# A change to a kernel

A Trainium2 kernel in raw Bass. Each change is traced through the code before it is run; then its result is given, and at the end why.

## The inputs

From the reference program:

~~~python
kernel_name = 'mk_gps_d2_gnn_r32_6c3144'
~~~

The reference program's inputs, by name, type and shape:

~~~text
x: float32 [3125, 256]
src: int32 [50000]
dst: int32 [50000]
edge_weight: float32 [50000]
L0_gnn_Ws: float32 [4, 256, 64]
L0_gnn_bs: float32 [4, 64]
L0_gnn_aw: float32 [4, 129]
L0_gnn_ab: float32 [4]
L0_mix_W_qkv: float32 [256, 768]
L0_mix_b_qkv: float32 [768]
L0_mix_W_out: float32 [256, 256]
L0_mix_b_out: float32 [256]
L0_ffn_gate_w: float32 [256, 16]
L0_ffn_gate_b: float32 [16]
L0_ffn_w1: float32 [16, 256, 512]
L0_ffn_b1: float32 [16, 512]
L0_ffn_w2: float32 [16, 512, 256]
L0_ffn_b2: float32 [16, 256]
L0_ffn_gamma: float32 [256]
L0_ffn_beta: float32 [256]
L1_gnn_W: float32 [256, 256]
L1_gnn_att_src: float32 [4, 64]
L1_gnn_att_dst: float32 [4, 64]
L1_gnn_bias: float32 [256]
L1_mix_w_norm1: float32 [256]
L1_mix_w_qkv: float32 [256, 768]
L1_mix_w_out: float32 [256, 256]
L1_mix_b_out: float32 [256]
L1_mix_w_norm2: float32 [256]
L1_ffn_Wr: float32 [256, 8]
L1_ffn_br: float32 [8]
L1_ffn_W1: float32 [8, 256, 512]
L1_ffn_b1: float32 [8, 512]
L1_ffn_W2: float32 [8, 512, 256]
L1_ffn_b2: float32 [8, 256]
L1_ffn_gamma: float32 [256]
L1_ffn_beta: float32 [256]
~~~

## The kernel

This version passes the check below. Parts that the changes do not touch are left out, as marked.

~~~python
from contextlib import ExitStack
import concourse.bass as bass
from concourse import mybir
F32 = mybir.dt.float32
I32 = mybir.dt.int32
U32 = mybir.dt.uint32
BF16 = mybir.dt.bfloat16
ALU = mybir.AluOpType
ACT = mybir.ActivationFunctionType
AX = mybir.AxisListType.X
P = 128
NN = 3125
NP = 125
TN = 25
D = 256
DC = D // P
H = 4
HD = D // H
NE = 50000
EC = -(-NE // P)
ELAST = NE - (P - 1) * EC
EVEN = 112
NARROW = 48
SLOT_GROUPS = (slice(0, NARROW), slice(NARROW, EC))
# ... lines 25 to 30 left out
G1_BINS = -(-NN // B1)
G1_N = (NE + G1_BINS * (P - 1)) // P
# ... lines 33 to 37 left out
R1 = 4
# ... lines 39 to 51 left out
TOPK = 2
X_N = (NN * TOPK + E0 * (P - 1)) // P
# ... lines 54 to 59 left out
class Order:
    def __init__(self, eng, sem):
        self.eng, self.sem, self.n, self.off = eng, sem, 0, None
    def done(self, ins):
        ins.then_inc(self.sem, 1)
        self.n += 1
        return ins
    def value(self):
        return self.n if self.off is None else self.off + self.n
    def settle(self):
        self.eng.wait_ge(self.sem, self.value())
    def settle_alone(self):
        wait_alone(self.eng, self.sem, self.value())
    def enter(self, i, per):
        self.start, self.per, self.off = self.n, per, i * per
    def leave(self, count):
        assert self.n - self.start == self.per, (self.n - self.start, self.per)
        self.n, self.off = self.start + self.per * count, None
def wait_alone(eng, sem, value):
    eng.wait_ge(sem, value)
    eng.nop(nofuse=True)
def spread(ap, *shape):
    return ap.to_broadcast(list(shape))
def rank_count_bins(o, bins, cnt, junk, iota, b, n):
    o.settle_alone()
    for j in range(n):
        o.done(o.eng.tensor_scalar(junk[:, j], bins, iota[0:bins.shape[0], bass.ds(b + j, 1)], 0.0, ALU.is_equal, ALU.add,
                                   accum_out=cnt[:, bass.ds(b + j, 1)]))
def rank_bases(o, first, total, prefix, groups, start, one, size, nbins):
    o.done(o.eng.tensor_scalar(groups, total, (size - 1) / 2.0, 1.0 / size, ALU.add, ALU.mult))
    o.settle()
    o.done(o.eng.tensor_scalar(groups, groups, MAGIC, MAGIC, ALU.add, ALU.subtract))
    o.settle()
    o.done(o.eng.tensor_tensor_scan(start, one[0:groups.shape[0], 0:nbins], groups, 0.0, ALU.mult, ALU.add))
    o.settle()
    o.done(o.eng.tensor_tensor(start, start, groups, ALU.subtract))
    o.settle()
    o.done(o.eng.tensor_scalar(first, start, float(size), -1.0, ALU.mult, ALU.add))
    o.settle()
    o.done(o.eng.tensor_tensor(first, first, prefix, ALU.add))
    o.settle()
def rank_slots_bins(o, slot, bins, first, masks, runnings, one, iota, b, n):
    o.settle_alone()
    for j in range(n):
        o.done(o.eng.tensor_scalar(masks[:, j], bins, iota[0:bins.shape[0], bass.ds(b + j, 1)], None, ALU.is_equal))
    o.settle_alone()
    for j in range(n):
        o.done(o.eng.tensor_tensor_scan(runnings[:, j], one, masks[:, j], first[:, bass.ds(b + j, 1)], ALU.mult, ALU.add))
    for j in range(n):
        o.settle_alone()
        o.done(o.eng.copy_predicated(slot, masks[:, j].bitcast(mybir.dt.uint16), runnings[:, j]))
def group_bins(o, bin_of, column, reached, ps_column, ps_row, iota_groups, nbins, ngroups, s_col, s_row, done):
    o.eng.sem_inc(s_col, 1)
    o.eng.wait_ge(s_row, 2 * done + 1)
    o.done(o.eng.tensor_copy(column[0:nbins, :], ps_column[0:nbins, 0:1]))
    o.settle()
    o.eng.tensor_scalar(reached[0:nbins, 0:ngroups], iota_groups[0:nbins, 0:ngroups], column[0:nbins, :], None,
                        ALU.is_ge).then_inc(s_col, 1)
    o.eng.wait_ge(s_row, 2 * done + 2)
    o.done(o.eng.tensor_scalar(bin_of, ps_row[0:1, 0:ngroups], 1.0, None, ALU.subtract))
def turn_starts(nc, pe, start, ps_column, ps_row, reached, ident, one, nbins, ngroups, s_col, s_row, done):
    pe.wait_ge(s_col, 2 * done + 1)
    n = start.shape[0]
    nc.tensor.transpose(ps_column[0:nbins, 0:n], start[:, 0:nbins], ident[0:n, 0:n]).then_inc(s_row, 1)
    pe.wait_ge(s_col, 2 * done + 2)
    nc.tensor.matmul(ps_row[0:1, 0:ngroups], one[0:nbins, 0:1], reached[0:nbins, 0:ngroups], start=True, stop=True).then_inc(s_row, 1)
# ... lines 126 to 132 left out
def sorted_rows(o, row, tile, lane, slot, tiles):
    split_index(o, tile, lane, slot, P)
    o.done(o.eng.scalar_tensor_tensor(row, lane, float(tiles), tile, ALU.mult, ALU.add))
    o.settle()
# ... lines 137 to 142 left out
def layer_norm_stats(o, x, st, mean, rstd, tmp):
    over_tiles(o, lambda t: o.eng.bn_stats(st[:, bass.ds(t, 1), :], x[:, bass.ds(t, 1), :].rearrange("p a d -> p (a d)")))
    turn_stats(o, st, mean, rstd, tmp)
def turn_stats(o, st, mean, rstd, tmp):
    o.settle()
    o.done(o.eng.tensor_tensor(mean, st[:, :, 1], st[:, :, 4], ALU.add))
    o.done(o.eng.tensor_tensor(tmp, st[:, :, 1], st[:, :, 4], ALU.subtract))
    o.done(o.eng.tensor_tensor(rstd, st[:, :, 2], st[:, :, 5], ALU.add))
    o.settle()
    o.done(o.eng.tensor_scalar(mean, mean, 0.5, None, ALU.mult))
    o.done(o.eng.tensor_tensor(tmp, tmp, tmp, ALU.mult))
    o.done(o.eng.tensor_scalar(rstd, rstd, 1.0 / D, None, ALU.mult))
    o.settle()
    o.done(o.eng.scalar_tensor_tensor(rstd, tmp, 0.25, rstd, ALU.mult, ALU.add))
    o.settle()
def load_weight(eng, dst, src, sem):
    eng.dma_start(dst, src.rearrange("(c p) n -> p c n", p=P)).then_inc(sem, 16)
def tile_places(ps):
    return [ps[:, j // 2, j % 2 * DC * NP:(j % 2 + 1) * DC * NP].rearrange("p (c n) -> p c n", c=DC) for j in range(TB)]
def keep_transposed(act, sem, xT, ps):
# ... lines 163 to 174 stand in the diff
            out=to, out_offset=bass.IndirectOffsetOnAxis(ap=row[:, t:t + 1].bitcast(U32), axis=0),
            in_=record[:, t, :], in_offset=None).then_inc(s_scat[run % 2], 16)
def place_digits(o, row, record, lane, edge, high, low, key, slot, tile):
    v = o.eng
    o.done(v.tensor_copy(slot, row))
    o.done(v.scalar_tensor_tensor(key, record[:, :, 0], float(B1), record[:, :, 1], ALU.mult, ALU.add))
    o.settle()
    o.done(v.tensor_scalar(key, key, 1.0, None, ALU.add))
    split_index(o, lane, tile, slot, G1_N)
# ... lines 184 to 193 left out
        at = slice(n * P, min(wide, (n + 1) * P))
        o.done(o.eng.tensor_scalar(tiles[:, at], iota[:, 0:at.stop - at.start], float(n * P - 1), None, ALU.add))
def scatters_landed(pool, s_scat, count):
    for half in range(2):
        pool.wait_ge(s_scat[half], 16 * sum(t // RUN % 2 == half for t in range(count)))
class Memory:
# ... lines 200 to 205 left out
    def sb(self, name, shape, dt=F32):
        return self.ctx.enter_context(self.nc.sbuf_tensor(f"{self.stage}_{name}", shape, dt))
    def ps(self, name, shape, dt=F32):
        bank = self.ctx.enter_context(self.nc.psum_tensor(f"{self.stage}_{name}", [P, 512], dt))
# ... lines 210 to 217 left out
        self.sems.append(self.nc.alloc_semaphore(f"{self.stage}_{name}"))
        return self.sems[-1]
def stage_project0(nc, a, k):
# ... lines 221 to 226 stand in the diff
        wgt = m.sb("wgt", [P, EC])
        key = m.sb("key", [P, EC])
        whole = m.sb("whole", [P, EC])
        rest = m.sb("rest", [P, EC])
        slot = m.sb("slot", [P, EC])
        mask = m.sb("mask", [P, RB, EC], BF16)
        running = m.sb("running", [P, RB, EC])
        ones = m.sb("ones", [P, EC])
        iota_g = m.sb("iota_g", [P, G1_N])
        reached = m.sb("reached", [P, G1_N])
        column = m.sb("column", [P, 1])
# ... lines 238 to 241 left out
        bin_of1 = m.sb("bin_of1", [P, EC], BF16)
        record0 = m.sb("record0", [P, EC, 4])
        row0 = m.sb("row0", [P, EC], I32)
        cnt = m.sb("cnt", [P, P])
        prefix = m.sb("prefix", [P, P])
        total = m.sb("total", [P, P])
        groups = m.sb("groups", [P, P])
        start = m.sb("start", [P, P])
        first = m.sb("first", [P, P])
# ... lines 251 to 254 left out
        st = m.sb("st", [NP, TN, 6])
        mean = m.sb("mean", [NP, TN])
        rstd = m.sb("rstd", [NP, TN])
        tmp = m.sb("tmp", [NP, TN])
# ... lines 259 to 264 left out
        wout = m.sb("wout", [P, DC, D])
        bout = m.sb("bout", [NP, D])
# ... lines 267 to 275 left out
        qsum = m.sb("qsum", [NP, TN])
# ... lines 277 to 280 left out
        kv = m.sb("kv", [P, DC, D])
        kvT = m.sb("kvT", [P, DC, D])
        kw = m.sb("kw", [P, DC, D])
        cnorm = m.sb("cnorm", [P, DC])
        qv = m.sb("qv", [NP, 2, D])
        qvT = m.sb("qvT", [P, 4, NP])
        part = m.sb("part", [NP, D])
        ps_rank = m.ps("ps_rank", [P, 2, P])
        ps_T = m.ps("ps_T", [P, 4, P])
        ps_qk = m.ps("ps_qk", [P, 2 * D])
        ps_vf = m.ps("ps_vf", [P, 2 * D])
        ps_a = m.ps("ps_a", [P, 2, H])
# ... lines 293 to 298 stand in the diff
        s_src = m.sem("edge_sources")
        s_edges = m.sem("edges")
        s_w = m.sem("weights")
# ... lines 302 to 305 left out
        s_cnt = m.sem("counted")
        s_base = m.sem("bases")
        s_col = m.sem("bin_starts")
        s_row = m.sem("bin_starts_turned")
        s_rows = m.sem("rows_known")
        s_scat = [m.sem(f"scattered{i}") for i in range(2)]
# ... lines 312 to 316 left out
        s_proj = m.sem("projected")
# ... lines 318 to 338 left out
        s_mix = m.sem("mixed")
        s_mixd = m.sem("mix_kept")
# ... lines 341 to 344 left out
        def _(sp):
            sp.wait_ge(s_none, 3)
            for t, s, sem in ((src, a["src"], s_src), (dst, a["dst"], s_edges), (wgt, a["edge_weight"], s_edges)):
# ... lines 348 to 350 left out
                sp.dma_start(t[P - 1:P, 0:ELAST], s[(P - 1) * EC:NE].rearrange("(p c) -> p c", p=1)).then_inc(sem, 16)
            sp.wait_ge(s_list, 1)
            sp.dma_start(k["sorted0"][0:P * G0_TILES, :].rearrange("(p t) f -> p (t f)", p=P), pad[:]).then_inc(s_fill0, 16)
# ... lines 354 to 362 left out
            sp.dma_start(bout[:], a["L0_mix_b_out"].partition_broadcast(NP)).then_inc(s_w, 16)
# ... lines 364 to 372 left out
            sp.sem_inc(s_tab, 16)
# ... lines 374 to 380 left out
        def _(pool):
# ... lines 382 to 385 left out
            nc.gpsimd.iota(k["number"][:], [[0, 1]], base=0, channel_multiplier=1,
                           allow_small_or_imprecise_dtypes=True).then_inc(s_const, 1)
            nc.gpsimd.iota(spots[:].rearrange("p (a b) -> p a b", b=SPREAD), [[0, G0_TILES // SPREAD], [1, SPREAD]], base=0,
                           channel_multiplier=NN // P, allow_small_or_imprecise_dtypes=True).then_inc(s_const, 1)
            nc.gpsimd.memset(k["ident"][:], 0.0).then_inc(s_const, 1)
            nc.gpsimd.memset(k["before"][:], 1.0).then_inc(s_const, 1)
            nc.gpsimd.memset(k["one"][:], 1.0).then_inc(s_const, 1)
            nc.gpsimd.iota(k["pairs"][:], [[1, TOPK * TN]], base=X_N * P - NP * TOPK * TN, channel_multiplier=TOPK * TN
                           ).then_inc(s_pad, 1)
            pool.wait_ge(s_const, 7)
            nc.gpsimd.affine_select(out=k["ident"][:], in_=k["ident"][:], compare_op=ALU.not_equal, fill=1.0, base=0,
                                    pattern=[[-1, P]], channel_multiplier=1).then_inc(s_const, 1)
            nc.gpsimd.affine_select(out=k["before"][:], in_=k["before"][:], compare_op=ALU.is_ge, fill=0.0, base=-1,
# ... lines 399 to 405 stand in the diff
            o = Order(act, s_a)
            act.wait_ge(s_var, 1)
            nc.scalar.activation(rstd[:], rstd[:], ACT.Sqrt, bias=k["eps5"][0:NP, :]).then_inc(s_std, 1)
# ... lines 409 to 411 left out
            def step(t, last):
                if not last:
                    keep_xT(t + 1)
                o.enter(t, 3) if not last else None
# ... lines 416 to 424 left out
                act.sem_inc(s_sq, 1)
# ... lines 426 to 434 left out
            act.sem_inc(s_sq, 1)
# ... lines 436 to 442 left out
            nc.scalar.activation(kw[:], ps_mix[:], ACT.Copy).then_inc(s_kws, 1)
# ... lines 444 to 447 left out
            def keep_qvT(t):
                wait_alone(act, s_qvT, t + 1)
                wait_alone(act, s_mix, t + 1)
                nc.scalar.activation(qvT[:], ps_T[:, :, 0:NP], ACT.Copy).then_inc(s_qvTs, 1)
# ... lines 452 to 458 left out
        def _(dve):
# ... lines 460 to 475 left out
            o.done(nc.vector.tensor_scalar(slot[:, ELAST:], k["iota"][:, 0:EC - ELAST], float(P), float(P * G0_TILES + P - 1), ALU.mult, ALU.add))
# ... lines 477 to 486 left out
            dve.sem_inc(s_cnt, 1)
# ... lines 488 to 498 left out
            dve.wait_ge(s_base, 1)
# ... lines 500 to 518 left out
            for n, g in enumerate(SLOT_GROUPS):
                if n == 0:
                    slots_of_all_bins(g)
                else:
                    with dve.Fori(0, G0_BINS // RB) as b:
                        o.enter(b, 3 * RB)
                        rank_slots_bins(o, slot[:, g], bin_of0[:, g], first, mask[:, :, g], running[:, :, g], ones[:, g], k["iota"], b * RB, RB)
                        o.leave(G0_BINS // RB)
                o.settle()
                sorted_rows(o, running[:, 0, g], whole[:, g], rest[:, g], slot[:, g], G0_TILES)
                nc.vector.tensor_copy(row0[:, g], running[:, 0, g]).then_inc(s_rows, 1)
            group_bins(o, k["bin0"][:], column, reached, ps_vf, ps_qk, iota_g, G0_BINS, G0_N + 8, s_col, s_row, 0)
            o.done(nc.vector.tensor_copy(key[:], dst[:]))
            o.done(nc.vector.memset(k["record1"][:], 0.0))
            o.done(nc.vector.memset(cnt[:], 0.0))
            o.settle()
            split_index(o, rest[:], whole[:], key[:], G1_BINS)
            o.done(nc.vector.scalar_tensor_tensor(bin_of1[:], rest[:], -NOWHERE, whole[:], ALU.mult, ALU.max))
            o.done(nc.vector.tensor_scalar(slot[:, ELAST:], k["iota"][:, 0:EC - ELAST], float(P), float(P * G1_N + P - 1), ALU.mult, ALU.add))
# ... lines 538 to 545 stand in the diff
            for c in range(DC):
                for j in range(2):
                    o.settle()
                    o.done(nc.vector.tensor_tensor(wprod[:].rearrange("p (h o) -> p h o", h=H),
# ... lines 550 to 554 left out
            for j in range(2):
                o.settle()
                o.done(nc.vector.tensor_tensor(wprod[0:NP].rearrange("p (h o) -> p h o", h=H),
                                               bias[:, 3 * D:].rearrange("p (h o) -> p h o", h=H),
                                               awb[0:NP, :, j * HD:(j + 1) * HD], ALU.mult))
                o.settle()
# ... lines 561 to 573 stand in the diff
                nc.vector.tensor_tensor(k["a_src"][:, bass.ds(t, 1), :].rearrange("p a h -> p (a h)"), ps_a[0:NP, 0, :],
                                        biasa[:, 0, :], ALU.add)
                wait_alone(dve, s_tab, t * 16 + 16)
                o.done(nc.vector.tensor_tensor(feat[:, D:], ps_a[0:NP, 1, :], biasa[:, 1, :], ALU.add))
                nc.vector.tensor_tensor(feat[:, 0:D], ps_vf[0:NP, D:], bias[:, 3 * D:], ALU.add).then_inc(s_feat, 1)
# ... lines 579 to 587 stand in the diff
                o.done(nc.vector.reciprocal(ksum[:], ksum[:]))
                o.settle()
                nc.vector.tensor_scalar(k2[:], k2[:], ksum[:], None, ALU.mult).then_inc(s_k2, 1)
                o.leave(TN - 2) if not isinstance(t, int) else None
            norm(0)
            dve.wait_ge(s_xT, 1)
            norm(1)
            with dve.Fori(0, TN - 2) as t:
                step(t, True)
# ... lines 597 to 609 stand in the diff
            o.done(nc.vector.reciprocal(cnorm[:], cnorm[:]))
            o.settle()
            for c in range(DC):
                nc.vector.tensor_scalar(kv[:, c, :], ps_kv[:, c, :], cnorm[:, c:c + 1], float(NN) ** -0.5,
                                        ALU.mult, ALU.mult).then_inc(s_kvs, 1)
            dve.wait_ge(s_sq, TN + 1)
            o.done(nc.vector.tensor_scalar(qsum[:], qsum[:], 1e-7, None, ALU.add))
            o.settle()
            o.done(nc.vector.reciprocal(qsum[:], qsum[:]))
            o.settle()
            o.done(nc.vector.tensor_tensor(tmp[:], qsum[:], qsum[:], ALU.mult))
            o.settle()
            nc.vector.tensor_tensor(q4sum[:], q4sum[:], tmp[:], ALU.mult).then_inc(s_qn, 1)
            dve.wait_ge(s_qr, 1)
            o.done(nc.vector.tensor_scalar(q4sum[:], q4sum[:], 1e-12, None, ALU.max))
            o.settle()
            o.done(nc.vector.reciprocal(q4sum[:], q4sum[:]))
            o.settle()
# ... lines 628 to 647 stand in the diff
            pe.wait_ge(s_const, 9)
            pe.wait_ge(s_cnt, 1)
            mm(ps_rank[:, 0, 0:G0_BINS], k["before"][:], cnt[:, 0:G0_BINS], start=True, stop=True)
            mm(ps_rank[:, 1, 0:G0_BINS], k["one"][:], cnt[:, 0:G0_BINS], start=True, stop=True).then_inc(s_base, 1)
            turn_starts(nc, pe, start, ps_vf, ps_qk, reached, k["ident"], k["one"], G0_BINS, G0_N + 8, s_col, s_row, 0)
            pe.wait_ge(s_pad, 2)
            pe.wait_ge(s_w, 16 * 10)
            mm(ps_kv[:].rearrange("p a d -> p (a d)"), zrow[:, 0:P], w[:, 0, 0:2 * D], start=True, stop=False, skip_group_check=True)
            mm(ps_cn[:].rearrange("p a d -> p (a d)"), zrow[:, 0:P], w[:, 0, 0:2 * DC], start=True, stop=False, skip_group_check=True)
            def turn_xn(t):
                wait_alone(pe, s_xn, t + 1)
                for c in range(DC):
                    last = nc.tensor.transpose(ps_T[:, c, 0:NP], xn[:, c * P:(c + 1) * P], k["ident"][0:NP, 0:NP])
                last.then_inc(s_xT, 1)
            def project(t):
# ... lines 663 to 665 left out
                for ps, at in ((ps_qk[0:NP, :], w[:, :, 0:2 * D]), (ps_vf[0:NP, :], w[:, :, 2 * D:]),
                                   (ps_a[0:NP].rearrange("p j h -> p (j h)"), wa[:].rearrange("p c j h -> p c (j h)"))):
                    for c in range(DC):
                        last = mm(ps, xT[:, c, :], at[:, c], start=c == 0, stop=c == DC - 1)
                last.then_inc(s_proj, 1)
            def add_kv(t):
                wait_alone(pe, s_k4, t + 1)
                for c in range(DC):
                    mm(ps_kv[:, c, :], k2[:, c * P:(c + 1) * P], v[:, bass.ds(t, 1), :].rearrange("p a d -> p (a d)"), start=False, stop=False,
                       skip_group_check=True)
                for c in range(DC):
                    last = mm(ps_cn[:, c, :], k4[:, c * P:(c + 1) * P], k["one"][0:NP, 0:2], start=False, stop=False,
# ... lines 678 to 683 stand in the diff
            with pe.Fori(1, TN - 1) as t:
                turn_xn(t + 1)
                add_kv(t - 1)
                project(t + 1)
            add_kv(TN - 2)
            add_kv(TN - 1)
# ... lines 690 to 699 stand in the diff
                for b in range(DC):
                    last = nc.tensor.transpose(pT[:, b, c * P:(c + 1) * P], kv[:, c, b * P:(b + 1) * P], k["ident"][:])
            last.then_inc(s_kvT, 1)
            pe.wait_ge(s_kvTs, 1)
            for c in range(DC):
                for b in range(DC):
                    last = mm(ps_mix[:, c, :], kvT[:, b, c * P:(c + 1) * P], wout[:, b, :], start=b == 0, stop=b == DC - 1)
# ... lines 707 to 725 stand in the diff
        RING = 8
        PARTS = 3
        AHEAD = 3
# ... lines 729 to 752 left out
        lane, edge, high, low, key, slot, tile = [digits[:, n, :] for n in range(7)]
# ... lines 754 to 768 left out
        s_rows = [m.sem(f"rows{i}") for i in range(RING)]
# ... lines 770 to 784 left out
        s_col = m.sem("column_room")
        block = ctx.enter_context(nc.Block(no_gpsimd_drain=True))
        def column(i, q):
# ... lines 788 to 791 left out
        def _(sp):
            sp.dma_start(rec[:, 0:G0_TILES, :].rearrange("p t f -> p (t f)"),
                         k["sorted0"][0:P * G0_TILES, :].rearrange("(p t) f -> p (t f)", p=P)).then_inc(s_in, 16)
# ... lines 795 to 801 left out
        def _(pool):
            pool.wait_ge(s_idx, 1)
            for s in range(G0_N):
                if s >= RING:
                    wait_alone(pool, s_agg, s - RING + 1)
                for j in range(2):
# ... lines 808 to 810 left out
                    ).then_inc(s_rows[s % RING], 16)
# ... lines 812 to 822 left out
        def _(dve):
# ... lines 824 to 826 left out
                    last = nc.vector.tensor_scalar(hot[:, q * 2 + j, :], k["iota"][:, 0:NP],
                                                   rec[:, bass.ds(s * 2 + j, 1), 1:2].rearrange("p a b -> p (a b)"), None, ALU.is_equal)
                last.then_inc(s_hot, 1)
            def scores(s, q, i):
# ... lines 831 to 837 left out
                dve.wait_ge(s_rows[q], i * 32 + 32)
# ... lines 839 to 845 left out
            def accumulate(s, q):
                before = state[:, (q - 1) % RING, :]
# ... lines 848 to 853 left out
            def mark(c, q):
                wait_alone(dve, s_col, c + 1)
                at = bass.ds(c, 1)
                for n, digit in enumerate((high, low)):
                    last = v.tensor_scalar(marks[:, q // 2 % 2, n, :], k["iota"][:], lane[:, at], digit[:, at], ALU.is_equal, ALU.mult)
# ... lines 859 to 866 left out
            v.tensor_copy(identb[:], k["ident"][:]).then_inc(s_pick, 1)
# ... lines 868 to 893 left out
            dve.sem_inc(s_srck, 1)
            peeled = o.n
            def step(s, q, i):
                first, over = i is not None and isinstance(i, int), i is None
# ... lines 898 to 903 left out
                if not over:
                    scores(s, q, i)
                    one_hot(s + AHEAD, (q + AHEAD) % RING)
                    if first and s == AHEAD:
                        places = Order(dve, s_place)
                        mine = slice(SCATTERS, SCATTERS + PLANE_EDGES)
                        number_tiles(places, tiles, k["iota"])
                        place_digits(places, k["row1"][:, mine], k["record1"][:, mine, :], lane, edge, high, low, key, slot, tile)
                        dve.sem_inc(s_digits, 1)
# ... lines 913 to 920 left out
        def _(act):
# ... lines 922 to 930 left out
            def step(s, q, i):
                if i is not None:
# ... lines 933 to 937 left out
                    if placing(i, q, 0):
                        c = column(i, q)
                        wait_alone(act, s_col, c + 1)
# ... lines 941 to 948 left out
            act.sem_inc(s_keep, RING)
# ... lines 950 to 953 left out
        def _(pe):
# ... lines 955 to 973 left out
            def step(s, q, i):
# ... lines 975 to 979 left out
                if placing(i, q, 1):
# ... lines 981 to 986 left out
                    last.then_inc(s_col, 1)
            pe.wait_ge(s_blank, 2)
            for n in range(2):
                nc.tensor.matmul(k["ps_plane"][n], marks[:, n, 0, :], steps[:, n, 0:WIDE], start=True, stop=False, skip_group_check=True
                                 ).then_inc(s_col, 1)
            pe.wait_ge(s_pick, 2)
            nc.tensor.matmul(ps_A[:, 0, 0:GROUPS], k["one"][0:1, :], bins[:], start=True, stop=True).then_inc(s_bin, 1)
# ... lines 994 to 1008 left out
def stage_gate(nc, a, k):
    with ExitStack() as ctx:
        m = Memory(nc, ctx, "g")
        st = m.sb("st", [NP, TN, 6])
        mean = m.sb("mean", [NP, TN])
        rstd = m.sb("rstd", [NP, TN])
        tmp = m.sb("tmp", [NP, TN])
# ... lines 1016 to 1022 left out
        which = m.sb("which", [NP, TOPK, TN])
        cnt = m.sb("cnt", [NP, E0])
        prefix = m.sb("prefix", [NP, E0])
        total = m.sb("total", [NP, E0])
        groups = m.sb("groups", [NP, E0])
        start = m.sb("start", [NP, E0])
        first = m.sb("first", [NP, E0])
        slot = m.sb("slot", [NP, TOPK * TN])
        mask = m.sb("mask", [NP, E0, TOPK * TN])
        running = m.sb("running", [NP, E0, TOPK * TN])
        ones = m.sb("ones", [NP, E0 * TOPK * TN])
        earlier = m.sb("earlier", [NP, E0])
        column = m.sb("column", [P, 1])
        reached = m.sb("reached", [P, X_N + 2])
        ps_T = m.banks("ps_T", 3)
        ps_L = m.ps("ps_L", [P, TB, E0])
        ps_rank = m.ps("ps_rank", [P, 2, E0])
# ... lines 1040 to 1051 left out
        s_cnt = m.sem("counted")
        s_base = m.sem("bases")
        s_col = m.sem("bin_starts")
        s_row = m.sem("bin_starts_turned")
# ... lines 1056 to 1066 left out
        def _(act):
# ... lines 1068 to 1070 left out
            nc.scalar.activation(rstd[:], rstd[:], ACT.Sqrt, bias=k["eps5"][0:NP, :]).then_inc(s_std, 1)
# ... lines 1072 to 1075 left out
            nc.scalar.activation(tmp[:], tmp[:], ACT.Exp).then_inc(s_e, 1)
        @block.vector
        def _(dve):
# ... lines 1079 to 1091 left out
            dve.sem_inc(s_var, 1)
# ... lines 1093 to 1114 left out
            iota = spread(k["iota"][0:NP, 0:E0].unsqueeze(1), NP, TN, E0)
# ... lines 1116 to 1131 left out
            v.tensor_tensor(tmp[:], best[:, 1, :], best[:, 0, :], ALU.subtract).then_inc(s_d, 1)
            flat = which[:].rearrange("p r t -> p (r t)")
            pairs = [NP, E0, TOPK * TN]
            o.done(v.tensor_tensor(mask[:], spread(flat.unsqueeze(1), *pairs), spread(k["iota"][0:NP, 0:E0].unsqueeze(2), *pairs),
                                   ALU.is_equal))
# ... lines 1137 to 1141 left out
            dve.sem_inc(s_cnt, 1)
            o.done(v.tensor_tensor_scan(earlier[:], k["one"][0:NP, 0:E0], cnt[:], 0.0, ALU.mult, ALU.add))
# ... lines 1144 to 1152 left out
            dve.wait_ge(s_base, 1)
# ... lines 1154 to 1168 left out
        def _(pe):
            rows = k["normed"]
            pe.wait_ge(s_w, 16 * 3)
            nc.tensor.transpose(ps_b[:, 0:E0 * F0 // P], b1r[:], k["ident"][0:E0 * F0 // P, 0:E0 * F0 // P]).then_inc(s_b, 1)
# ... lines 1173 to 1176 left out
                        last = nc.tensor.transpose(place[:, c, :], rows[:, u * TB + j, c * P:(c + 1) * P], k["ident"][0:NP, 0:NP])
# ... lines 1178 to 1187 left out
            pe.wait_ge(s_cnt, 1)
            nc.tensor.matmul(ps_rank[0:NP, 0, :], k["before"][0:NP, 0:NP], cnt[:], start=True, stop=True)
            nc.tensor.matmul(ps_rank[0:NP, 1, :], k["one"][0:NP, 0:NP], cnt[:], start=True, stop=True).then_inc(s_base, 1)
            turn_starts(nc, pe, start, ps_T[:, 0], ps_T[:, 1], reached, k["ident"], k["one"], E0, X_N + 2, s_col, s_row, 0)
def stage_experts(nc, a, k):
    with ExitStack() as ctx:
# ... lines 1194 to 1197 left out
        BETA = D // (X_N // RING)
# ... lines 1199 to 1227 left out
        s_col = m.sem("column_added")
# ... lines 1229 to 1247 left out
        def before(s, last):
# ... lines 1249 to 1300 left out
        def _(act):
# ... lines 1302 to 1304 left out
            def copy_w1(s):
# ... lines 1306 to 1308 left out
                else:
                    act.wait_ge(s_col, PLANE)
# ... lines 1311 to 1317 left out
            def step_at(c, q, i):
                if after(c, 2):
                    wait_alone(act, s_col, c - 1)
# ... lines 1321 to 1329 left out
        def _(dve):
# ... lines 1331 to 1333 left out
            number_tiles(o, tiles, k["iota"])
            place_digits(o, k["row1"][:, mine], k["record1"][:, mine, :], lane, edge, high, low,
                         *[temp[:, n * PLANE:(n + 1) * PLANE] for n in range(3)])
            dve.sem_inc(s_digits, 1)
            def mark(c, q, i):
                if after(c, 2):
                    wait_alone(dve, s_col, c - 1)
                at = bass.ds(c, 1)
                for n, digit in enumerate((high, low)):
                    last = v.tensor_scalar(marks[:, q % 2, n, :], k["iota"][:], lane[:, at], digit[:, at], ALU.is_equal, ALU.mult)
                last.then_inc(s_mark, 1)
            turns(dve, mark, PLANE)
            dve.wait_ge(s_col, PLANE)
# ... lines 1347 to 1363 left out
            def step(s, q, i):
# ... lines 1365 to 1369 left out
                if q == 0:
                    part = bass.ds(i * BETA, BETA)
# ... lines 1372 to 1376 left out
        def _(pe):
# ... lines 1378 to 1380 left out
                    last = nc.tensor.transpose(ps_x[q % 2][:, c, :], xs[:, q, c * P:(c + 1) * P], k["ident"][:])
# ... lines 1382 to 1405 left out
            def place(c, q, i):
# ... lines 1407 to 1411 left out
                last.then_inc(s_col, 1)
# ... lines 1413 to 1418 left out
def stage_project1(nc, a, k):
    with ExitStack() as ctx:
# ... lines 1421 to 1431 left out
        st = m.sb("st", [NP, 2, TN, 6])
        mean = m.sb("mean", [NP, 2, TN])
        var = m.sb("var", [NP, 2, TN])
        tmp = m.sb("tmp", [NP, 2, TN])
# ... lines 1436 to 1446 left out
        SPANS = ((0, 0, 3 * NP), (1, 3 * NP, 4 * NP), (2, 7 * NP, 3 * NP))
# ... lines 1448 to 1499 left out
        def _(sp):
# ... lines 1501 to 1513 left out
            sp.dma_start(k["table1"][NN:B1 * G1_BINS, :], zrow[0:extra, :]).then_inc(s_zero, 16)
            sp.dma_start(k["score1"][NN:, :], zrow[0:extra, 0:2 * H]).then_inc(s_zero, 16)
            sp.dma_start(k["table1"][B1 * G1_BINS:, :], zrow[:]).then_inc(s_zero, 16)
            to = k["table1"][0:NN, :].rearrange("(p t) d -> p t d", p=NP)
            for t in range(TN):
                sp.wait_ge(s_vxk, t + 1)
                sp.dma_start(to[:, t, 0:H * W1], lin[:, t % TB, :]).then_inc(s_tab, 16)
            sp.wait_ge(s_sc, 1)
            for rows_ in (slice(0, EVEN), slice(EVEN, NP)):
                sp.dma_start(to[rows_, :, H * W1:], score[rows_, :, 0:H]).then_inc(s_zero, 16)
# ... lines 1524 to 1599 left out
        def _(dve):
# ... lines 1601 to 1620 left out
            def measure_y(u):
# ... lines 1622 to 1626 left out
                v.scalar_tensor_tensor(var[:, 0, at], tmp[:, 0, at], 0.25, var[:, 0, at], ALU.mult, ALU.add).then_inc(s_var[0], 1)
# ... lines 1628 to 1647 left out
            def scales(u):
# ... lines 1649 to 1653 left out
                v.scalar_tensor_tensor(back[:, at], mean[:, 1, at], -1.0, unroots[:, u, 1, :], ALU.mult, ALU.mult).then_inc(s_back, 1)
# ... lines 1655 to 1660 left out
            def project(u):
# ... lines 1662 to 1678 left out
                for c, t0, size, bank, at in PIECES:
                    begin = SPANS[bank][1] + at
# ... lines 1681 to 1720 left out
            dve.sem_inc(s_wa, 1)
# ... lines 1722 to 1751 left out
            dve.sem_inc(s_sc, 1)
# ... lines 1753 to 1766 left out
        def _(pe):
            mm = nc.tensor.matmul
# ... lines 1769 to 1783 left out
                        last = nc.tensor.transpose(place[:, c, :], rows[:, u * TB + j, c * P:(c + 1) * P], k["ident"][0:NP, 0:NP])
# ... lines 1785 to 1811 left out
            mm(ps_kv, zrow[:, 0:P], w[:, 0, 0:DC * (P + 1)], start=False, stop=True, skip_group_check=True).then_inc(s_kv, 1)
            pe.wait_ge(s_l, 1)
            nc.tensor.transpose(ps_T[0:H, 0, 0:NP], least[:], k["ident"][0:NP, 0:NP]).then_inc(s_lT, 1)
            pe.wait_ge(s_l, 2)
            mm(ps_T[:, 1, 0:H], leastb[:], k["ident"][0:H, 0:H], start=True, stop=True).then_inc(s_lT, 1)
def stage_edges1(nc, a, k):
    with ExitStack() as ctx:
        m = Memory(nc, ctx, "e1")
        TG = 8
# ... lines 1821 to 1828 left out
        wout, bout, n2, normed, kvz = k["wout_p1"], k["bout_p1"], k["n2"], k["normed"], k["kvz"]
# ... lines 1830 to 1840 left out
        to = m.sb("to", [P, G1_BINS])
# ... lines 1842 to 1844 left out
        at = G1_BINS * (W1 + 1)
# ... lines 1846 to 1889 left out
        s_rows = [m.sem(f"rows{j}") for j in range(RING)]
# ... lines 1891 to 1916 left out
        s_mix = m.sem("mix_outputs")
# ... lines 1918 to 1950 left out
        def row_of(t3, t):
            return t3[:, bass.ds(t, 1), :].rearrange("p a d -> p (a d)")
# ... lines 1953 to 1957 left out
        def _(sp):
# ... lines 1959 to 1966 left out
            for n, part in enumerate(PARTS):
                sp.wait_ge(s_done, n + 1)
                for h in range(H):
                    sp.dma_start(out_of[:, part, h * HD:(h + 1) * HD], acc[h * B1:(h + 1) * B1, part, 0:HD]).then_inc(s_out, 16)
            sp.wait_ge(s_out, 16 * H * len(PARTS))
        @block.gpsimd
        def _(pool):
            for i in range(TURNS):
# ... lines 1975 to 1977 left out
                for q in range(TG):
# ... lines 1979 to 1981 left out
                    ).then_inc(s_rows[j], 16)
        @block.vector
        def _(dve):
# ... lines 1985 to 1991 left out
                v.tensor_tensor(hot[:, j], spread(k["iota"][:, 0:B1].unsqueeze(1), P, TG, B1),
                                spread(rec[:, bass.ds(i * TG, TG), 1:2], P, TG, B1), ALU.is_equal).then_inc(s_hot, 1)
            def mark(i, j, u):
                dve.wait_ge(s_rows[j], 128 * (u + 1 + (j == RING - 1)))
# ... lines 1996 to 2015 left out
            def add_tile(i, j, q):
                before = state[:, j, q - 1, 0:W1] if q else state[:, (j - 1) % RING, TG - 1, 0:W1]
# ... lines 2018 to 2029 left out
            def raise_tops(i, add):
# ... lines 2031 to 2040 left out
                dve.sem_inc(s_top, 1)
# ... lines 2042 to 2066 left out
                dve.sem_inc(s_spr, 1)
            def column(t2, at):
# ... lines 2069 to 2079 left out
            o.done(v.tensor_copy(bins[:], k["bin1"][:]))
# ... lines 2081 to 2083 left out
            v.tensor_copy(identb[:], k["ident"][:]).then_inc(s_const, 1)
# ... lines 2085 to 2093 left out
            v.tensor_scalar(pick[:], spread_bins[0:G1_BINS], k["number"][0:G1_BINS, :], None, ALU.is_equal).then_inc(s_pick, 1)
# ... lines 2095 to 2121 left out
            def add_mix(t):
                wait_alone(dve, s_mix, t + 1)
                v.scalar_tensor_tensor(row_of(normed, t), row_of(normed, t), rms[:, bass.ds(t, 1)], ps_out, ALU.mult, ALU.add).then_inc(s_h, 1)
                wait_alone(dve, s_h, t + 1)
                v.tensor_tensor(row_of(k["x"], t), row_of(k["x"], t), row_of(normed, t), ALU.add).then_inc(s_x, 1)
# ... lines 2127 to 2137 left out
            def step(i, j, u):
                over = u is None
                before, two_before = (j - 1) % RING, (j - 2) % RING
# ... lines 2141 to 2163 left out
            def enter(u):
                o.enter(u - 1, per)
# ... lines 2166 to 2175 left out
            for part in PARTS:
# ... lines 2177 to 2187 left out
                v.tensor_tensor(acc[:, part, 0:HD], acc[:, part, 0:HD], spread(w, P, n, HD), ALU.mult).then_inc(s_done, 1)
# ... lines 2189 to 2198 left out
        def _(act):
# ... lines 2200 to 2218 left out
            def add_squares(t):
                wait_alone(act, s_h, t + 1)
                nc.scalar.activation(square, row_of(normed, t), ACT.Square, accum_out=k["ms"][:, bass.ds(t, 1)]).then_inc(s_sq, 1)
# ... lines 2222 to 2241 left out
            nc.scalar.activation(turned[:], ps_mT[0:G1_BINS, 1, 0:2 * P].rearrange("p (a b) -> p a b", a=2), ACT.Copy).then_inc(s_binTk, 1)
# ... lines 2243 to 2250 left out
        def _(pe):
            mm = nc.tensor.matmul
# ... lines 2253 to 2263 left out
                    last = nc.tensor.transpose(ps_mT[:, q // HALF, q % HALF * P:(q % HALF + 1) * P], marked[:, q, :], k["ident"][:])
# ... lines 2265 to 2306 left out
                        last = nc.tensor.transpose(ps_attT[:, c, :], att[:, c * P:(c + 1) * P], k["ident"][0:NP, 0:NP])
                    last.then_inc(s_attT, 1)
            def outputs(t, i):
                if a_tile(t):
# ... lines 2311 to 2313 left out
                    mm(ps_out, k["one"][0:1, 0:NP], bout[0:1, :], start=False, stop=True).then_inc(s_mix, 1)
# ... lines 2315 to 2318 left out
                last = nc.tensor.transpose(ps_mT[0:G1_BINS, 1, n * P:(n + 1) * P], t[:], k["ident"][:])
# ... lines 2320 to 2327 left out
def stage_ffn1(nc, a, k, out):
    with ExitStack() as ctx:
# ... lines 2330 to 2339 left out
        st = m.sb("st", [NP, TN, 6])
        mean = m.sb("mean", [NP, TN])
        rstd = m.sb("rstd", [NP, TN])
        back = m.sb("back", [NP, TN])
        tmp = m.sb("tmp", [NP, TN])
        added = m.sb("added", [NP, D])
        total = m.sb("total", [P, DC])
# ... lines 2347 to 2353 left out
        which = m.sb("which", [1, TOPK])
# ... lines 2355 to 2399 left out
        s_tot = m.sem("total")
# ... lines 2401 to 2424 left out
        ENDS = [(u * TB, (u + 1) * TB) for u in range(NB - 1)] + [(TN - 5, TN - 3), (TN - 3, TN - 2), (TN - 2, TN - 1), (TN - 1, TN)]
# ... lines 2426 to 2431 left out
        def _(sp):
# ... lines 2433 to 2446 left out
            to = out.rearrange("(p t) d -> p t d", p=NP)
# ... lines 2448 to 2463 left out
        def _(act):
# ... lines 2465 to 2496 left out
            def root_of_result(n):
                begin, end = ENDS[n]
# ... lines 2499 to 2520 left out
        def _(dve):
# ... lines 2522 to 2580 left out
            iota = k["iota"][0:1, 0:E1]
# ... lines 2582 to 2632 left out
            def finish(n):
                begin, end = ENDS[n]
# ... lines 2635 to 2657 left out
        def _(pe):
            mm = nc.tensor.matmul
            one = k["one"]
# ... lines 2661 to 2665 left out
                        last = nc.tensor.transpose(place[:, c, :], rows[:, u * TB + j, c * P:(c + 1) * P], k["ident"][0:NP, 0:NP])
                last.then_inc(s_xT, 1)
            pe.wait_ge(s_w, 16 * 4)
            nc.tensor.transpose(ps_b1, b1_rows[:], k["ident"][0:E1 * FC, 0:E1 * FC]).then_inc(s_b1, 1)
# ... lines 2670 to 2784 left out
def kernel(**inputs):
# ... lines 2786 to 2791 left out
    for name in INPUTS:
        value = np.ascontiguousarray(inputs[name])
# ... lines 2794 to 2798 left out
~~~

## The check

Each version is built for the chip and then run in the instruction-level simulator with its race detector on. The run must end, and the outputs must be finite and agree with the reference within bounds. A version can fail by a data race, a semaphore race, a deadlock, NaN or inf, wrong values, a read of memory that it has not written, or a refusal by the build. The simulator fills memory that was never written with NaN and refuses most reads of bytes that still belong to an earlier tile. The race detector takes semaphore waits and drains, with what follows from them, as order. Queue order serves between TensorE's matmuls and transposes, except in the row-tile case below; on another engine it does not order a compute instruction's write after an earlier compute instruction's read, whatever the distance. It also counts as data races, when nothing orders them, two engines on one PSUM bank and 32-partition quadrant, reads included; two matmuls from different row tiles of one tiling mode into one bank and quadrant; and two Pool instructions in which different Q7 cores both read or both write the same 16 partitions, the cores being counted from each operand's start partition. A wait on an engine's compute instruction covers its earlier compute instructions. Most reads of SBUF or PSUM bytes last written under another tensor's name are refused, padding included.

## Change 1, to the kernel above

~~~diff
--- before.py
+++ after.py
@@ -163,12 +163,15 @@
     flat = xT.rearrange("p t c n -> p (t c n)")
     act.activation(flat[:, 0:4 * DC * NP].rearrange("p (b n) -> p b n", b=2), ps[:, 0:2, 0:2 * DC * NP], ACT.Copy)
     act.activation(flat[:, 4 * DC * NP:], ps[:, 2, 0:DC * NP], ACT.Copy).then_inc(sem, 1)
-def scatter_records(pool, to, row, record, s_scat, begin, end, s_rows=None, groups=()):
+def scatter_records(pool, to, row, record, s_scat, begin, end, s_rows=None, groups=(), stops=()):
     starts = [g.start for g in groups]
     for t in range(begin, end):
         run = t // RUN
         if t in starts:
             pool.wait_ge(s_rows, starts.index(t) + 1)
+        for at, sem, value in stops:
+            if at == t:
+                pool.wait_ge(sem, value)
         if run >= 2 and t % RUN == 0:
             pool.wait_ge(s_scat[run % 2], 16 * RUN * (run // 2))
         pool.indirect_dma_start(
@@ -221,6 +224,7 @@
     with ExitStack() as ctx:
         m = Memory(nc, ctx, "p0")
         RB = 5
+        COUNTED, PROJECT, PACE, MIX, MIX_PACE = 60, 70, 10, 330, 5
         assert G0_BINS % RB == 0
         src = m.sb("src", [P, EC], I32)
         dst = m.sb("dst", [P, EC], I32)
@@ -293,6 +297,7 @@
         ps_kv = m.ps("ps_kv", [P, DC, D])
         ps_cn = m.ps("ps_cn", [P, DC, 2])
         ps_mix = m.ps("ps_mix", [P, 2, D])
+        mixed = [ps_mix, ps_qk.rearrange("p (j d) -> p j d", j=2)]
         s_const = m.sem("const")
         s_none = m.sem("no_edges")
         s_x = m.sem("x")
@@ -399,7 +404,10 @@
                                     pattern=[[1, P]], channel_multiplier=-1).then_inc(s_const, 1)
             nc.gpsimd.memset(zrow[:], 0.0).then_inc(s_pad, 1)
             pool.wait_ge(s_fill0, 16)
-            scatter_records(pool, k["sorted0"], row0, record0, s_scat, 0, EC, s_rows, SLOT_GROUPS)
+            stops = [(COUNTED, s_base, 2)]
+            stops += [(PROJECT + PACE * t, s_proj, t + 1) for t in range(TN)]
+            stops += [(MIX + MIX_PACE * u, s_mix, 2 * u + 2) for u in range(TN // 2)]
+            scatter_records(pool, k["sorted0"], row0, record0, s_scat, 0, EC, s_rows, SLOT_GROUPS, stops)
             scatters_landed(pool, s_scat, EC)
         @block.scalar
         def _(act):
@@ -538,8 +546,14 @@
             o.done(nc.vector.tensor_copy(k["record1"][:, :, 0], src[:]))
             o.done(nc.vector.tensor_copy(k["record1"][:, :, 1], rest[:]))
             dve.wait_ge(s_x, 32)
-            layer_norm_stats(o, k["x"], st, mean[:], rstd[:], tmp[:])
+            for t in range(TN):
+                o.done(nc.vector.bn_stats(st[:, t, :], k["x"][:, t, :]))
+            turn_stats(o, st, mean[:], rstd[:], tmp[:])
             dve.sem_inc(s_var, 1)
+            for b in range(0, TN * R1, RB):
+                rank_count_bins(o, bin_of1[:], cnt, mask, k["iota"], b, RB)
+            o.settle()
+            dve.sem_inc(s_cnt, 1)
             dve.wait_ge(s_std, 1)
             o.done(nc.vector.reciprocal(rstd[:], rstd[:]))
             dve.wait_ge(s_w, 16 * 10)
@@ -561,13 +575,21 @@
                 o.done(nc.vector.tensor_reduce(biasa[:, j, :], wprod[0:NP].rearrange("p (h o) -> p h o", h=H),
                                                AX, ALU.add))
             o.settle()
+            dve.wait_ge(s_base, 2)
+            o.done(nc.vector.tensor_copy(prefix[:], ps_rank[:, 0, :]))
+            o.done(nc.vector.tensor_copy(total[:], ps_rank[:, 1, :]))
+            o.settle()
+            rank_bases(o, first[:], total[:], prefix[:], groups[:], start[:], k["one"], P, P)
+            group_bins(o, k["bin1"][:], column, reached, ps_vf, ps_qk, iota_g, G1_BINS, G1_N, s_col, s_row, 1)
             def row_of(t3, t):
                 return t3[:, bass.ds(t, 1), :].rearrange("p a d -> p (a d)")
+            def slots(t, j, n):
+                rank_slots_bins(o, slot[:], bin_of1[:], first, mask, running, ones[:], k["iota"], t * R1 + j, n)
             def norm(t):
                 nc.vector.tensor_scalar(xn[:], k["x"][:, bass.ds(t, 1), :].rearrange("p a d -> p (a d)"), mean[:, bass.ds(t, 1)],
                                         rstd[:, bass.ds(t, 1)], ALU.subtract, ALU.mult).then_inc(s_xn, 1)
             def step(t, norm_ahead):
-                o.enter(t, 3 + R1) if not isinstance(t, int) else None
+                o.enter(t, 3 + 3 * R1) if not isinstance(t, int) else None
                 wait_alone(dve, s_proj, t + 1)
                 nc.vector.tensor_tensor(qk[:].rearrange("p a d -> p (a d)"), ps_qk[0:NP, :], bias[:, 0:2 * D], ALU.add).then_inc(s_evac, 1)
                 nc.vector.tensor_tensor(row_of(v, t), ps_vf[0:NP, 0:D], bias[:, 2 * D:3 * D], ALU.add)
@@ -579,9 +601,10 @@
                 if norm_ahead:
                     wait_alone(dve, s_xT, t + 2)
                     norm(t + 2)
-                rank_count_bins(o, bin_of1[:], cnt, mask, k["iota"], t * R1, R1)
+                slots(t, 0, R1 // 2)
                 wait_alone(dve, s_sum, t * 2 + 2)
                 nc.vector.tensor_scalar(sums[:], sums[:], -1.0 / D, None, ALU.mult).then_inc(s_cen, 1)
+                slots(t, R1 // 2, R1 // 2)
                 wait_alone(dve, s_sq, t + 1)
                 o.done(nc.vector.tensor_scalar(ksum[:], ksum[:], 1e-7, None, ALU.add))
                 o.settle()
@@ -597,13 +620,8 @@
             for t in range(TN - 2, TN):
                 step(t, False)
             o.settle()
-            dve.sem_inc(s_cnt, 1)
-            dve.wait_ge(s_base, 2)
-            o.done(nc.vector.tensor_copy(prefix[:], ps_rank[:, 0, :]))
-            o.done(nc.vector.tensor_copy(total[:], ps_rank[:, 1, :]))
-            o.settle()
-            rank_bases(o, first[:], total[:], prefix[:], groups[:], start[:], k["one"], P, P)
-            group_bins(o, k["bin1"][:], column, reached, ps_vf, ps_qk, iota_g, G1_BINS, G1_N, s_col, s_row, 1)
+            sorted_rows(o, running[:, 0], whole[:], rest[:], slot[:], G1_N)
+            o.done(nc.vector.tensor_copy(k["row1"][:], running[:, 0]))
             dve.wait_ge(s_cn, 1)
             o.done(nc.vector.tensor_scalar(cnorm[:], cnorm[:], 1e-12, None, ALU.max))
             o.settle()
@@ -628,20 +646,20 @@
             o.done(nc.vector.tensor_tensor(qsum[:], qsum[:], q4sum[:], ALU.mult))
             o.settle()
             dve.sem_inc(s_mixd, 1)
-            with dve.Fori(0, TN) as t:
-                o.enter(t, 2 + 3 * R1)
-                xt = k["x"][:, bass.ds(t, 1), :].rearrange("p a d -> p (a d)")
+            def mix(t, b):
+                xt = row_of(k["x"], t)
                 wait_alone(dve, s_mix, t + 2)
-                o.done(nc.vector.tensor_tensor(part[:], ps_mix[0:NP, 1, :], bout[:], ALU.add))
-                o.settle()
-                o.done(nc.vector.scalar_tensor_tensor(part[:], ps_mix[0:NP, 0, :], qsum[:, bass.ds(t, 1)], part[:], ALU.mult, ALU.add))
+                o.done(nc.vector.tensor_tensor(part[:], mixed[b][0:NP, 1, :], bout[:], ALU.add))
+                o.settle()
+                o.done(nc.vector.scalar_tensor_tensor(part[:], mixed[b][0:NP, 0, :], qsum[:, bass.ds(t, 1)], part[:], ALU.mult, ALU.add))
                 o.settle()
                 nc.vector.tensor_tensor(xt, xt, part[:], ALU.add).then_inc(s_mixd, 1)
-                rank_slots_bins(o, slot[:], bin_of1[:], first, mask, running, ones[:], k["iota"], t * R1, R1)
-                o.leave(TN)
-            o.settle()
-            sorted_rows(o, running[:, 0], whole[:], rest[:], slot[:], G1_N)
-            o.done(nc.vector.tensor_copy(k["row1"][:], running[:, 0]))
+            with dve.Fori(0, TN // 2) as u:
+                o.enter(u, 4)
+                for b in range(2):
+                    mix(u * 2 + b, b)
+                o.leave(TN // 2)
+            mix(TN - 1, 0)
         @block.tensor
         def _(pe):
             mm = nc.tensor.matmul
@@ -678,6 +696,10 @@
                               skip_group_check=True)
                 last.then_inc(s_kv, 1)
             pe.sem_inc(s_kv, 1)
+            pe.wait_ge(s_cnt, 2)
+            mm(ps_rank[:, 0, :], k["before"][:], cnt[:], start=True, stop=True)
+            mm(ps_rank[:, 1, :], k["one"][:], cnt[:], start=True, stop=True).then_inc(s_base, 1)
+            turn_starts(nc, pe, start, ps_vf, ps_qk, reached, k["ident"], k["one"], G1_BINS, G1_N, s_col, s_row, 1)
             for t in range(2):
                 turn_xn(t)
                 project(t)
@@ -690,10 +712,6 @@
             mm(ps_kv[:].rearrange("p a d -> p (a d)"), zrow[:, 0:P], w[:, 0, 0:2 * D], start=False, stop=True, skip_group_check=True)
             mm(ps_cn[:].rearrange("p a d -> p (a d)"), zrow[:, 0:P], w[:, 0, 0:2 * DC], start=False, stop=True,
                skip_group_check=True).then_inc(s_kvd, 1)
-            pe.wait_ge(s_cnt, 2)
-            mm(ps_rank[:, 0, :], k["before"][:], cnt[:], start=True, stop=True)
-            mm(ps_rank[:, 1, :], k["one"][:], cnt[:], start=True, stop=True).then_inc(s_base, 1)
-            turn_starts(nc, pe, start, ps_vf, ps_qk, reached, k["ident"], k["one"], G1_BINS, G1_N, s_col, s_row, 1)
             pe.wait_ge(s_kvs, 2)
             pT = ps_T[:].rearrange("p a d -> p (a d)").rearrange("p (b e) -> p b e", b=DC)
             for c in range(DC):
@@ -707,19 +725,25 @@
             last.then_inc(s_kw, 1)
             pe.wait_ge(s_kws, 1)
             pe.sem_inc(s_mix, 1)
-            with pe.Fori(0, TN) as t:
+            def mix(t, b):
                 wait_alone(pe, s_qv, t + 1)
                 for j in range(2):
                     for c in range(DC):
                         last = nc.tensor.transpose(ps_T[:, j * DC + c, 0:NP], qv[:, j, c * P:(c + 1) * P], k["ident"][0:NP, 0:NP])
                 last.then_inc(s_qvT, 1)
                 wait_alone(pe, s_qvTs, t + 1)
-                wait_alone(pe, s_mixd, t + 1)
+                wait_alone(pe, s_mixd, 1 if isinstance(t, int) and t == 0 else t)
                 for j in range(2):
                     for c in range(DC):
-                        last = mm(ps_mix[0:NP, j, :], qvT[:, j * DC + c, :], (kw if j == 0 else wout)[:, c, :], start=c == 0,
+                        last = mm(mixed[b][0:NP, j, :], qvT[:, j * DC + c, :], (kw if j == 0 else wout)[:, c, :], start=c == 0,
                                   stop=c == DC - 1)
                 last.then_inc(s_mix, 1)
+            for t in range(2):
+                mix(t, t)
+            with pe.Fori(1, TN // 2) as u:
+                for b in range(2):
+                    mix(u * 2 + b, b)
+            mix(TN - 1, 0)
 def stage_edges0(nc, a, k):
     with ExitStack() as ctx:
         m = Memory(nc, ctx, "e0")
~~~

### Trace

**Step 1. The hunks.**
- `scatter_records`: adds `stops`, extra Pool waits before chosen scatters.
- Constants COUNTED=60, PROJECT=70, PACE=10, MIX=330, MIX_PACE=5.
- `mixed = [ps_mix, ps_qk viewed as (j d)]`: a second mix bank.
- Pool: builds `stops` on `s_base`, `s_proj`, `s_mix`.
- DVE before projection: unrolled `bn_stats`, counts of 100 bins into `cnt`, earlier `s_cnt` increment.
- DVE after weights: `s_base` 2, `prefix`/`total`, `rank_bases`, `group_bins` 1 on `ps_vf`, `ps_qk`.
- DVE `step`: counts become two slot passes of two bins each; `per` becomes 3+3*R1.
- DVE after steps: `sorted_rows` and `row1` move here.
- DVE mix: `part` computed from `mixed[b]`, two turns per trip, slot work removed.
- PE: rank matmuls and `turn_starts` moved before `turn_xn(0)`; mix alternates banks and waits `s_mixd` at t.

**Step 2. Pool stops.** EC is 391. The stops lie at t=60 (`s_base` 2), 70, 80, ..., 310 (`s_proj` 1 to 25) and 330, 335, ..., 385 (`s_mix` 2, 4, ..., 24). PE brings `s_proj` to 25 and `s_mix` to 1+25=26, so every value is reachable. Does any of these depend on scatters after 48? The printed DVE and PE lines wait on no `s_scat`; only `scatter_records` and `scatters_landed` do, on Pool. `s_rows` for group two comes from DVE before the counts, while Pool at t=48 needs only that from the other engines. No cycle is printed.

**Step 3. Early counts.** `for b in range(0, TN * R1, RB)` gives b=0, 5, ..., 95. Each call opens with `o.settle_alone()`, so the junk write to `mask[:, 0..4]` follows the previous call's completed instructions. `cnt` was memset and settled. Then `o.settle()` and `sem_inc(s_cnt, 1)` bring `s_cnt` to 2. PE waits `s_cnt` 2 before reading `cnt` and overwriting `ps_rank`, whose first-round readers are earlier DVE instructions. The unrolled `bn_stats` writes disjoint `st[:, t, :]`, and `turn_stats` settles first. This closes.

**Step 4. Early bases and starts.** PE reaches `s_cnt` 2 after `s_pad` and `s_w`; DVE increments before it waits `s_base` 2. PE then needs `s_col` 3 and 4; DVE gives 3 in `group_bins` after round 0 gave 2, waits `s_row` 3, gives 4 and waits `s_row` 4. There is no cycle. Can `project(0)` overwrite `ps_qk` while DVE reads `bin_of` from it? That read is a DVE instruction before `norm(0)`, and `turn_xn(0)` waits `s_xn` 1, set by `norm(0)`. A wait on an engine's compute instruction covers its earlier compute instructions, so the bank is free. The Trainium skill's bank collision rule is met by the same wait.

**Step 5. Slots in `step`.** `slots(t, 0, 2)` has 2 masks, 2 scans and 2 predicated copies: 6. Twice that is 12=3*R1, plus `feat[:, D:]`, the `ksum` add and the reciprocal: 15=3+3*R1. `Order.leave` agrees. Mask reuse by the second half follows its opening `settle_alone`, and each predicated copy settles on the one before. Bins t*4+j cover 0 to 99. `first` was settled inside `rank_bases`; the pad entries of `slot` are still set earlier. `sorted_rows` follows `o.settle()`, and `running[:, 0]` is read after settling. The values match the old order of work.

**Step 6. The second bank.** Is `ps_qk` idle when PE writes `mixed[1]` at t=1? Its last reader is the DVE `qk` add, which PE follows through `s_kvs`, incremented by later DVE work. For turn t the bank was last read by DVE turn t-2. `s_mixd` starts at 1 and is t after turn t-2: t=2 waits 2, t=3 waits 3, t=24 waits 24. The first two wait 1. The reads precede the incrementing `xt` add in DVE order. The bank side is closed. `[P, 512]` as two halves of 256 keeps one matmul in one bank.

**Step 7. `part` across turns.** There is one `part` of `[NP, D]`. In turn t the last instruction is `tensor_tensor(xt, xt, part[:], ALU.add).then_inc(s_mixd, 1)`; it reads `part` and is not counted by `o`. The next turn begins with `wait_alone(dve, s_mix, t + 2)` and then writes `part`. What orders that write after the earlier read?

In the old code PE waited `s_mixd` t+1 before the matmuls of turn t, and t+1 is reached only when the `xt` add of turn t-1 is done. DVE's wait on `s_mix` t+2 therefore carried that order back to DVE. Now PE waits only t.

By hand: turn 0 on DVE waits `s_mix` 2, writes `part`, settles twice, and issues the `xt` add that would raise `s_mixd` from 1 to 2. PE turn 1 waits `s_mixd` 1, already true, so `s_mix` can be 3 before that add has finished. DVE turn 1 passes `s_mix` 3 and writes `part` from `mixed[1]`. No wait on `s_mixd` 2 lies between. In a middle trip, t=13: PE waits 13, which is turn 11's add; turn 12's add raises it to 14. The last, t=24, waits 24, while turn 23's add makes 25. The gap is in every turn from 1 on.

**Step 8. Other orders for that pair.** `o.settle()` after the second `part` write comes before the `xt` add, so it does not cover it. The first `o.settle()` in the next turn follows the offending write. The removed `rank_slots_bins` settled only `o` instructions, so PE's wait was the carrier. ACT's printed `keep_qvT` waits `s_qvT` and `s_mix` t+1, neither of which needs the current add. The ACT lines that make `qv` are left out; a wait there on `s_mixd` cannot be seen.

Queue order on DVE does not count for a write after an earlier read under the check's rule. On the chip, the Trainium skill's Vector engine page says the DRAIN is a start-to-start gap, not a data-visibility fence.

**Step 9. Rest of mix.** `o.enter(u, 4)` matches two counted instructions in each of two turns; 12 trips plus `mix(24, 0)` make 25. PE peels 0 and 1, loops u=1..11, then does 24. `xt` differs per turn, so it brings no second conflict. `qvT` is guarded by `s_mix` t+1 on ACT.

**Step 10. Weighing.** The semaphores balance and the values look right. One fault stands: the write of `part` in turn 1 against turn 0's `xt` add reading it, unordered on DVE because PE now waits one turn less. It does not depend on the schedule, since a race detector looks for missing order. The forecast is a data race, unless an unprinted ACT line supplies the order.

Verdict before the run: it fails with a data race (chance of passing: 8 in 100).

### Result

The version failed with a data race.

~~~text
RaceCondition: Single-core race (core 0)
WRITE(p0_part) without proper synchronization with prior op READ(p0_part) which is DVE instruction #887, but this WRITE is only synchronized with DVE instructions through #886.
Prior Instruction I-2325 : DVE TensorTensor out=[dt.float32@keep_x_set:R[DVE_tmp_2330][[6400, 125], [1, 256]]] in=[dt.float32@keep_x_set:R[DVE_tmp_2330][[6400, 125], [1, 256]], dt.float32@p0_part_set:[[256, 125], [1, 256]]] op=AluOpType.add  update:S[p0_mix_kept]++1
Current Instruction I-2336 : DVE TensorTensor out=[dt.float32@p0_part_set:[[256, 125], [1, 256]]] in=[dt.float32@p0_ps_qk_set+256:[[512, 125], [1, 256]], dt.float32@p0_bout_set:[[256, 125], [1, 256]]] op=AluOpType.add  update:S[p0_vector_steps]++1
~~~

## Trying a fix

Step 7 found this fault: I-2325, DVE instruction #887, is the xt add that reads p0_part and raises p0_mix_kept; I-2336 is the next turn's write of part from ps_qk, synchronized only through #886. The DVE needs its own wait for that add; PE's shortened wait, which the second bank exists for, can stay.

~~~diff
--- before.py
+++ after.py
@@ -650,4 +650,5 @@
                 xt = row_of(k["x"], t)
                 wait_alone(dve, s_mix, t + 2)
+                wait_alone(dve, s_mixd, t + 1)
                 o.done(nc.vector.tensor_tensor(part[:], mixed[b][0:NP, 1, :], bout[:], ALU.add))
                 o.settle()
~~~

s_mixd is 1 before turn 0 and t + 1 once turn t - 1's add is done, so the new wait orders each write of part after the earlier read, across the loop's back edge and in the peeled turn too. It asks only for earlier DVE work, so no cycle arises, and Order's count of 4 is unchanged. It also chains the increments of s_mixd. What remains is a second fault behind this one, perhaps in left-out ACT lines. Chance of passing: 84 in 100.

The patched version passed the check.

The pass confirms that a DVE wait on `s_mixd` for t + 1 closes the pair, with the second bank and PE's wait for t kept; the patched version was not run on a chip. It cures the fault: the next turn's first write of `part` now waits for the `xt` add that reads it. "The DVE needs its own wait" says too much: by the printed waits a second copy of `part` chosen by `b` would also do, since PE's wait for t counts the `xt` add of turn t-2 and DVE's wait on `s_mix` carries that order back.

## Why change 1 failed

The deciding rule is the check's: DVE queue order does not order a write after an earlier read. Before the change two things ordered the pair. PE's wait for t + 1 was one. The old `rank_slots_bins` was the other: its masks came after the add, and its second `o.settle_alone()` waited for them, which by the check's rule covers the earlier add. The change removes both.

On a chip the outcome is unclear: the Trainium skill's Vector engine page measures unsafe same-engine reads after writes and says that the next op normally waits for the pipeline to empty, and neither settles this write after a read.

The trace in hindsight. Step 7 decided it, and its numbers for t = 1, 13 and 24 recount correctly. Step 8's conclusion that PE's wait was the carrier is false: the removed `rank_slots_bins` settled on `o` instructions issued after the `xt` add, and a wait on an engine's compute instruction covers its earlier compute instructions. Step 10, too, names only the PE wait. The forecast stands, because the change removes both orders. Steps 2 to 6 and 9 (scatter stops, early counts, 15 and 4 counted instructions per trip, the second bank) fit the pass of the patched version, which keeps all those lines. Step 8 left open a possible wait in unprinted ACT lines; the message shows that none supplied the order. The bank order of step 4 rests on printed waits; that no other cycle exists, and in step 6 that nothing else reads `ps_qk`, depend also on lines that are left out.

To carry over. When a second PSUM bank lets PE wait one turn less on a consumer, check every single-buffered scratch tile of that consumer whose reuse was ordered through the old PE wait, and see whether later settled work on that engine, which also ordered it, is moved away by the same change.
